# Two-layer self-attention convolution block with batch norm and pooled multi-head attention

A Trainium2 kernel in raw Bass, and a series of changes to it. Each change is traced through the code, then its result is given.

The kernel runs four 16 × 16 × 128 images through a spatial self-attention convolution with batch norm and ReLU, then through a second attention layer with eight heads over average-pooled keys and values, and adds the residual. The sync queue issues four loads in all and one store per image, and the Tensor, Scalar, Vector and Pool engines each run their own unrolled list of calls, with image b's second layer interleaved with the first layer of images b + 1 and b + 2. Eight PSUM banks are shared over time: bk_fg holds the f and g projections and later the output projection, bk_y the values and the convolution, bk_q the queries and then o_ps, bk_k the keys and values, and four banks the two score matrices and their transposes. Per-image SBUF buffers carry an image index and are not reused across images. All order between engines comes from semaphores, most with counts that grow by a fixed amount per image, such as f_kept, q_turned, v_kept, o_kept and res_kept.

## The inputs

The reference program's inputs, by name, type and shape:

~~~text
x: float32 [4, 16, 16, 128]
L0_conv_wf: float32 [128, 16]
L0_conv_bf: float32 [16]
L0_conv_wg: float32 [128, 16]
L0_conv_bg: float32 [16]
L0_conv_wh: float32 [128, 64]
L0_conv_bh: float32 [64]
L0_conv_wo: float32 [64, 128]
L0_conv_bo: float32 [128]
L0_conv_gamma: float32 [1]
L0_conv_wc: float32 [256, 128]
L0_conv_bc: float32 [128]
L0_conv_bn_scale: float32 [128]
L0_conv_bn_bias: float32 [128]
L0_conv_bn_mean: float32 [128]
L0_conv_bn_var: float32 [128]
L1_conv_w_q: float32 [128, 128]
L1_conv_b_q: float32 [128]
L1_conv_w_k: float32 [128, 128]
L1_conv_b_k: float32 [128]
L1_conv_w_v: float32 [128, 128]
L1_conv_b_v: float32 [128]
L1_conv_w_o: float32 [128, 128]
L1_conv_b_o: float32 [128]
~~~

## The kernel

This version passes the check below.

~~~python
from contextlib import ExitStack
import numpy as np
import concourse.bass as bass
from concourse import mybir
ALU = mybir.AluOpType
ACT = mybir.ActivationFunctionType
F32 = mybir.dt.float32
AX = mybir.AxisListType
P = 128
B, H, W, C = 4, 16, 16, 128
N = H * W
T = N // P
D0 = C // 8
DH = C // 2
HEADS, D = 8, 16
HALF, J = 2, 4
G = C // D
I, E = 4, 2
PIX = N // HEADS
PH, PW = H // 2, W // 2
POOLED = PH * PW
PP = POOLED // HEADS
M = G * PP
Q = 32
VW = D + 1
EPS = 1e-3
WARM = 5
TEMP = float(np.sqrt(D))
FIRST = {"wfg": 48, "bf": 1, "bg": 1, "var": 1, "x0": N}
PREP = {"wo_t": DH, "wc1": C, "wc2": C, "wh_t": C, "gamma": 1, "bc": 1, "bo": 1, "bh": 1, "bn_scale": 1,
        "bn_bias": 1, "bn_mean": 1, "ident": P}
KV = 2 * E * D + D
LATE = {"wkv": G * KV, "wq": C, "wo1": C, "bq": I, "bk": M, "bv": D, "inv_count": POOLED, "bo1": 1}
def columns(fields):
    at, out = 0, {}
    for name, width in fields.items():
        out[name] = slice(at, at + width)
        at += width
    return out, at
def build(nc, first_d, x_d, prep_d, late_d, out_t):
    with ExitStack() as ctx:
        def sb(name, *shape):
            return ctx.enter_context(nc.sbuf_tensor(name, [P, *shape], F32))
        def bank(name):
            return ctx.enter_context(nc.psum_tensor(name, [P, 512], F32))
        def sem(name):
            return ctx.enter_context(nc.semaphore(name))
        at_f, n_f = columns(FIRST)
        at_p, n_p = columns(PREP)
        at_l, n_l = columns(LATE)
        first, prep, late = sb("first", n_f), sb("prep", n_p), sb("late", n_l)
        def f_(name, rows=slice(0, P)):
            return first[rows, at_f[name]]
        def p_(name, rows=slice(0, P)):
            return prep[rows, at_p[name]]
        def l_(name, rows=slice(0, P)):
            return late[rows, at_l[name]]
        ident = p_("ident")
        x_rest = sb("x_rest", B - 1, N)
        f = sb("f", B, N)
        g = sb("g", B, N)
        wow = sb("wow", C)
        w3 = sb("w3", C)
        wsum = sb("wsum", C)
        var_eps, neg_half, rstd, bn_scale, bn_const, bn_mid, bn_bias = (
            sb(n, 1) for n in ("var_eps", "neg_half", "rstd", "bn_scale", "bn_const", "bn_mid", "bn_bias"))
        val0 = sb("val0", B, T, C)
        nmax0, sum0, rsum0 = sb("nmax0", B, T), sb("sum0", B, T), sb("rsum0", B, T)
        p0 = sb("p0", B, T, N)
        p0n = sb("p0n", B, T, N)
        pt0 = sb("pt0", B, T, T, P)
        y = sb("y", B, H + 1, W)
        xp_sum = sb("xp_sum", B, PH, PW)
        xp = sb("xp", B, POOLED)
        q_raw = sb("q_raw", B, N)
        q_heads = sb("q_heads", B, HALF, I, PIX)
        k_rows = sb("k_rows", B, HALF, J, M)
        k_heads = sb("k_heads", B, HALF, E, J, M)
        v_t = sb("v_t", B, HEADS, M)
        v_heads = sb("v_heads", B, HEADS // 2, 2, VW)
        max1 = sb("max1", B, HALF, E * J)
        d1 = sb("d1", B, HALF, E * J, M)
        p1 = sb("p1", B, HALF, E * J * M)
        pt1 = sb("pt1", B, HALF, 4, P)
        rsum1 = sb("rsum1", B, HALF * E * J)
        o_rows = sb("o_rows", B, HALF, J, E, D)
        o_cols = sb("o_cols", B, N)
        res = sb("res", B, N)
        warm, warm_exp = sb("warm", P), sb("warm_exp", 1)
        bk_fg, bk_y, bk_q, bk_k = bank("bk_fg"), bank("bk_y"), bank("bk_q"), bank("bk_k")
        bk_s0 = [bank("bk_s0a"), bank("bk_s0b")]
        bk_s1 = [bank("bk_s1a"), bank("bk_s1b")]
        wow_at, w3_at, c_at = slice(0, C), slice(C, 2 * C), slice(2 * C, 2 * C + 1)
        v0_ps = bk_y[:, 0:T * C]
        v1_ps = bk_y[:, 448:512]
        o_ps = bk_q[:, 0:HALF * E * J * VW]
        V0 = 2 * E * D
        first_in, x_in, prep_in, late_in = sem("first_in"), sem("x_in"), sem("prep_in"), sem("late_in")
        warm_clear, fg_clear, y_clear, k_clear, v_clear, v_ones = (
            sem("warm_clear"), sem("fg_clear"), sem("y_clear"), sem("k_clear"), sem("v_clear"), sem("v_ones"))
        wsum_made, wow_ps, wow_kept, w3_ps, w3_kept, c_kept = (
            sem("wsum_made"), sem("wow_ps"), sem("wow_kept"), sem("w3_ps"), sem("w3_kept"), sem("c_kept"))
        rstd_inputs, rstd_ready, bn_ready, dve_step = sem("rstd_inputs"), sem("rstd_ready"), sem("bn_ready"), sem("dve_step")
        fg_ps, f_kept, g_dve, g_act = sem("fg_ps"), sem("f_kept"), sem("g_dve"), sem("g_act")
        v0_done, v0_kept = sem("v0_done"), sem("v0_kept")
        s0_ps, max0_ready, exp0_done = sem("s0_ps"), sem("max0_ready"), sem("exp0_done")
        rsum0_ready, p0_dve, p0_pool = sem("rsum0_ready"), sem("p0_dve"), sem("p0_pool")
        pt0_ps, pt0_kept, y_ps, y_kept = sem("pt0_ps"), sem("pt0_kept"), sem("y_ps"), sem("y_kept")
        pooled, q_ps, q_turned, q_kept = sem("pooled"), sem("q_ps"), sem("q_turned"), sem("q_kept")
        kv_ps, k_biased, k_dve, k_act, vt_kept, v_ps_done, v_kept = (
            sem("kv_ps"), sem("k_biased"), sem("k_dve"), sem("k_act"), sem("vt_kept"), sem("v_ps_done"),
            sem("v_kept"))
        s1_ps, sub1_done, exp1_done, pt1_ps, pt1_kept, o_ps_done = (
            sem("s1_ps"), sem("sub1_done"), sem("exp1_done"), sem("pt1_ps"), sem("pt1_kept"), sem("o_ps_done"))
        o_kept, o_turned, res_ps, res_kept, stored = (sem("o_kept"), sem("o_turned"), sem("res_ps"),
                                                      sem("res_kept"), sem("stored"))
        def image(b):
            return f_("x0") if b == 0 else x_rest[:, b - 1, :]
        BLOCKS = [(e, j) for e in range(E) for j in range(J)]
        ACT_BLOCKS = 4
        DVE_IMAGES = 1
        def spread_block(b, e, j):
            return (k_heads[j * Q:(j + 1) * Q, b, :, e, j, :], k_rows[e * Q:(e + 1) * Q, b, :, j, :])
        block = ctx.enter_context(nc.Block())
        @block.sync
        def _(sp):
            sp.dma_start(first[:], first_d).then_inc(first_in, 16)
            sp.dma_start(prep[:], prep_d).then_inc(prep_in, 16)
            sp.dma_start(x_rest[:].rearrange("c b n -> c (b n)"), x_d).then_inc(x_in, 16)
            sp.dma_start(late[:], late_d).then_inc(late_in, 16)
            for b in range(B):
                sp.wait_ge(res_kept, b + 1)
                sp.dma_start(out_t[:, b * N:(b + 1) * N], res[:, b, :]).then_inc(stored, 16)
            sp.wait_ge(stored, 16 * B)
        @block.gpsimd
        def _(pool):
            nc.gpsimd.memset(f[:], 0.0).then_inc(fg_clear, 1)
            nc.gpsimd.memset(g[:], 0.0).then_inc(fg_clear, 1)
            nc.gpsimd.memset(neg_half[:], -0.5).then_inc(rstd_inputs, 1)
            pool.wait_ge(first_in, 16)
            nc.gpsimd.tensor_scalar(var_eps[:], f_("var"), EPS, None, ALU.add).then_inc(rstd_inputs, 1)
            pool.wait_ge(rstd_inputs, 2)
            nc.gpsimd.tensor_tensor(rstd[:], var_eps[:], neg_half[:], ALU.pow).then_inc(rstd_ready, 1)
            pool.wait_ge(prep_in, 16)
            nc.gpsimd.tensor_tensor(wsum[:], p_("wc1"), p_("wc2"), ALU.add).then_inc(wsum_made, 1)
            nc.gpsimd.memset(y[:, :, H, :], 0.0).then_inc(y_clear, 1)
            nc.gpsimd.memset(k_heads[:], 0.0).then_inc(k_clear, 1)
            nc.gpsimd.memset(v_heads[:], 0.0).then_inc(v_clear, 1)
            pool.wait_ge(v_clear, 1)
            for s in range(2):
                nc.gpsimd.memset(v_heads[64 * s:64 * s + 64, :, :, s, D:VW], 1.0).then_inc(v_ones, 1)
            pool.wait_ge(v_ones, 2)
            def norm_0(b, t):
                pool.wait_ge(rsum0_ready, T * (b - DVE_IMAGES) + t + 1)
                nc.gpsimd.tensor_tensor(p0n[:, b, t, :], p0[:, b, t, :], rsum0[:, b, t:t + 1].to_broadcast([P, N]),
                                        ALU.mult).then_inc(p0_pool, 1)
            def bias_q(b):
                if b == 0:
                    pool.wait_ge(late_in, 16)
                pool.wait_ge(q_turned, b + 1)
                nc.gpsimd.tensor_tensor(q_heads[:, b], q_raw[:, b, :].rearrange("c (s i p) -> c s i p", s=HALF, i=I),
                                        l_("bq").unsqueeze(1).unsqueeze(3).to_broadcast([P, HALF, I, PIX]),
                                        ALU.add).then_inc(q_kept, 1)
            for b in range(B):
                if b + 1 < B:
                    norm_0(b + 1, 0)
                    norm_0(b + 1, 1)
                bias_q(b)
        @block.tensor
        def _(pe):
            mm, turn = nc.tensor.matmul, nc.tensor.transpose
            def project_fg(b):
                pe.wait_ge(x_in if b else first_in, 16)
                if b >= 1:
                    pe.wait_ge(f_kept, b)
                    wait_g(b)
                if b >= 3:
                    pe.wait_ge(res_kept, b - 2)
                mm(bk_fg[0:48, 0:N], f_("wfg"), image(b), start=True, stop=True).then_inc(fg_ps, 1)
            def wait_g(images):
                pe.wait_ge(g_dve, min(images, DVE_IMAGES))
                if images > DVE_IMAGES:
                    pe.wait_ge(g_act, images - DVE_IMAGES)
            def weights_1():
                pe.wait_ge(prep_in, 16)
                mm(bk_y[0:DH, wow_at], p_("wo_t"), p_("wc1"), start=True, stop=True).then_inc(wow_ps, 1)
            def weights_2():
                pe.wait_ge(wow_kept, 1)
                mm(bk_y[:, w3_at], p_("wh_t", slice(0, DH)), wow[0:DH, :], start=True, stop=True)
                mm(bk_y[:, c_at], p_("wc1"), p_("bo"), start=True, stop=False)
                mm(bk_y[:, c_at], wow[0:DH, :], p_("bh", slice(0, DH)), start=False, stop=True).then_inc(w3_ps, 1)
            def values_0(b):
                if b == 0:
                    pe.wait_ge(w3_kept, 1)
                    pe.wait_ge(c_kept, 1)
                else:
                    pe.wait_ge(y_kept, b)
                for t in range(T):
                    last = mm(v0_ps[:, t * C:(t + 1) * C], image(b)[:, t * P:(t + 1) * P], w3[:], start=True, stop=True)
                last.then_inc(v0_done, 1)
            def scores_0(b, t):
                if t == 0:
                    if b == 0:
                        pe.wait_ge(fg_clear, 2)
                    pe.wait_ge(f_kept, b + 1)
                    wait_g(b + 1)
                if b >= 1:
                    pe.wait_ge(pt0_kept, T * (b - 1) + t + 1)
                mm(bk_s0[t][:, 0:N], g[:, b, t * P:(t + 1) * P], f[:, b, :], start=True, stop=True).then_inc(s0_ps, 1)
            def turn_0(b, t):
                if b == 0:
                    pe.wait_ge(prep_in, 16)
                if b < DVE_IMAGES:
                    pe.wait_ge(p0_dve, T * b + t + 1)
                else:
                    pe.wait_ge(p0_pool, T * (b - DVE_IMAGES) + t + 1)
                for m in range(T):
                    last = turn(bk_s0[t][:, m * P:(m + 1) * P], p0n[:, b, t, m * P:(m + 1) * P], ident)
                last.then_inc(pt0_ps, 1)
            def conv_0(b):
                if b == 0:
                    pe.wait_ge(wsum_made, 1)
                else:
                    pe.wait_ge(v_kept, 2 * b)
                pe.wait_ge(v0_kept, b + 1)
                mm(bk_y[:, 0:N], wsum[:], image(b), start=True, stop=False)
                pe.wait_ge(pt0_kept, T * (b + 1))
                for m in range(T):
                    last = mm(bk_y[:, 0:N].rearrange("c (t n) -> c t n", t=T), val0[:, b, m, :], pt0[:, b, :, m, :],
                              start=False, stop=(m == T - 1))
                last.then_inc(y_ps, 1)
            def queries(b):
                if b == 0:
                    pe.wait_ge(late_in, 16)
                if b >= 1:
                    pe.wait_ge(o_kept, HALF * b)
                pe.wait_ge(y_kept, b + 1)
                for s in range(HALF):
                    pixels = y[:, b, s * H // 2:(s + 1) * H // 2, :].rearrange("c h w -> c (h w)")
                    last = mm(bk_q[:, s * P:(s + 1) * P], pixels, l_("wq"), start=True, stop=True)
                last.then_inc(q_ps, 1)
            def keys_values(b):
                pe.wait_ge(pooled, b + 1)
                if b >= 1:
                    pe.wait_ge(k_biased, b)
                    pe.wait_ge(vt_kept, b)
                out = bk_k[0:KV, :].rearrange("c (h g p) -> c h g p", h=HEADS, g=G)
                for gk in range(G):
                    last = mm(out[:, :, gk, :], l_("wkv")[:, gk * KV:(gk + 1) * KV], xp[:, b, :], start=True, stop=True)
                last.then_inc(kv_ps, 1)
            def turn_values(b):
                pe.wait_ge(vt_kept, b + 1)
                pe.wait_ge(v0_kept, min(b + 2, B))
                pe.wait_ge(y_kept, b + 1)
                for k in range(HEADS // 2):
                    last = turn(v1_ps[:, k * D:(k + 1) * D],
                                v_t[V0:V0 + D, b, 2 * k:2 * k + 2, :].rearrange("c h m -> c (h m)"),
                                ident[V0:V0 + D, V0:V0 + D])
                last.then_inc(v_ps_done, 1)
            def scores_1(b, s):
                pe.wait_ge(q_kept, b + 1)
                pe.wait_ge(k_dve, b + 1)
                pe.wait_ge(k_act, b + 1)
                if b >= 1:
                    pe.wait_ge(pt1_kept, HALF * (b - 1) + s + 1)
                mm(bk_s1[s][:, :], q_heads[:, b, s].rearrange("c i p -> c (i p)"),
                   k_heads[:, b, s].rearrange("c e j m -> c (e j m)"), start=True, stop=True).then_inc(s1_ps, 1)
            def turn_1(b, s):
                pe.wait_ge(exp1_done, HALF * b + s + 1)
                for k in range(4):
                    last = turn(bk_s1[s][:, k * P:(k + 1) * P], p1[:, b, s, k * P:(k + 1) * P], ident)
                last.then_inc(pt1_ps, 1)
            def attend_1(b, s):
                pe.wait_ge(v_kept, 2 * (b + 1))
                pe.wait_ge(q_turned, b + 1)
                pe.wait_ge(pt1_kept, HALF * b + s + 1)
                for k in range(4):
                    at = (s * 4 + k) * 2 * VW
                    last = mm(o_ps[:, at:at + 2 * VW], pt1[:, b, s, k, :],
                              v_heads[:, b, s * 2 + k % 2].rearrange("m h v -> m (h v)"), start=True, stop=True)
                last.then_inc(o_ps_done, 1)
            def conv_1(b):
                pe.wait_ge(o_turned, b + 1)
                pe.wait_ge(f_kept, min(b + 3, B))
                wait_g(min(b + 3, B))
                if b >= 1:
                    pe.wait_ge(res_kept, b)
                mm(bk_fg[:, 0:N], l_("wo1"), o_cols[:, b, :], start=True, stop=True).then_inc(res_ps, 1)
            def warm_up():
                pe.wait_ge(warm_clear, 1)
                for _ in range(WARM):
                    mm(bk_k[:, 0:P], warm[:], warm[:], start=True, stop=True)
            warm_up()
            project_fg(0)
            weights_1()
            scores_0(0, 0)
            scores_0(0, 1)
            weights_2()
            values_0(0)
            turn_0(0, 0)
            turn_0(0, 1)
            project_fg(1)
            conv_0(0)
            scores_0(1, 0)
            scores_0(1, 1)
            values_0(1)
            for b in range(B):
                queries(b)
                keys_values(b)
                turn_values(b)
                if b >= 1:
                    conv_1(b - 1)
                if b + 1 < B:
                    turn_0(b + 1, 0)
                    turn_0(b + 1, 1)
                scores_1(b, 0)
                if b + 2 < B:
                    project_fg(b + 2)
                scores_1(b, 1)
                if b + 1 < B:
                    conv_0(b + 1)
                turn_1(b, 0)
                if b + 2 < B:
                    scores_0(b + 2, 0)
                    scores_0(b + 2, 1)
                    values_0(b + 2)
                turn_1(b, 1)
                attend_1(b, 0)
                attend_1(b, 1)
            conv_1(B - 1)
        @block.scalar
        def _(act):
            sc = nc.scalar
            def keep_f(b):
                act.wait_ge(fg_ps, b + 1)
                if b == 0:
                    act.wait_ge(fg_clear, 2)
                sc.activation(f[0:D0, b, :], bk_fg[0:D0, 0:N], ACT.Identity, bias=f_("bf", slice(0, D0))).then_inc(f_kept, 1)
            def keep_g(b):
                act.wait_ge(fg_ps, b + 1)
                sc.activation(g[0:D0, b, :], bk_fg[32:32 + D0, 0:N], ACT.Identity,
                              bias=f_("bg", slice(32, 32 + D0))).then_inc(g_act, 1)
            def keep_v0(b):
                act.wait_ge(v0_done, b + 1)
                sc.copy(val0[:, b].rearrange("m t c -> m (t c)"), v0_ps).then_inc(v0_kept, 1)
            def exp_0(b, t):
                act.wait_ge(max0_ready, T * b + t + 1)
                sc.activation(p0[:, b, t, :], bk_s0[t][:, 0:N], ACT.Exp, bias=nmax0[:, b, t:t + 1],
                              scale=1.0, accum_out=sum0[:, b, t:t + 1]).then_inc(exp0_done, 1)
            def keep_pt0(b, t):
                act.wait_ge(pt0_ps, T * b + t + 1)
                sc.copy(pt0[:, b, t].rearrange("m k n -> m (k n)"), bk_s0[t][:, 0:N]).then_inc(pt0_kept, 1)
            def norm_relu(b):
                act.wait_ge(y_ps, b + 1)
                if b == 0:
                    act.wait_ge(bn_ready, 1)
                sc.activation(y[:, b, 0:H, :].rearrange("c h w -> c (h w)"), bk_y[:, 0:N], ACT.Relu,
                              bias=bn_bias[:], scale=bn_scale[:]).then_inc(y_kept, 1)
            def keep_vt(b):
                act.wait_ge(kv_ps, b + 1)
                sc.copy(v_t[V0:V0 + D, b].rearrange("c h m -> c (h m)"), bk_k[V0:V0 + D, :]).then_inc(vt_kept, 1)
            def spread_keys(b):
                act.wait_ge(k_biased, b + 1)
                if b == 0:
                    act.wait_ge(k_clear, 1)
                for e, j in BLOCKS[:ACT_BLOCKS]:
                    last = sc.copy(*spread_block(b, e, j))
                last.then_inc(k_act, 1)
            def exp_1(b, s):
                act.wait_ge(sub1_done, HALF * b + s + 1)
                sc.activation(p1[:, b, s, :], d1[:, b, s].rearrange("n h m -> n (h m)"), ACT.Exp,
                              scale=1.0 / TEMP).then_inc(exp1_done, 1)
            def keep_pt1(b, s):
                act.wait_ge(pt1_ps, HALF * b + s + 1)
                sc.copy(pt1[:, b, s].rearrange("m k n -> m (k n)"), bk_s1[s][:, :]).then_inc(pt1_kept, 1)
            act.wait_ge(warm_clear, 1)
            sc.activation(warm_exp[:], warm[:, 0:1], ACT.Exp)
            keep_f(0)
            exp_0(0, 0)
            exp_0(0, 1)
            keep_v0(0)
            keep_pt0(0, 0)
            keep_pt0(0, 1)
            keep_f(1)
            keep_g(1)
            norm_relu(0)
            exp_0(1, 0)
            exp_0(1, 1)
            keep_v0(1)
            for b in range(B):
                keep_vt(b)
                spread_keys(b)
                if b + 1 < B:
                    keep_pt0(b + 1, 0)
                    keep_pt0(b + 1, 1)
                if b + 2 < B:
                    keep_f(b + 2)
                exp_1(b, 0)
                if b + 2 < B:
                    keep_g(b + 2)
                if b + 1 < B:
                    norm_relu(b + 1)
                exp_1(b, 1)
                keep_pt1(b, 0)
                if b + 2 < B:
                    exp_0(b + 2, 0)
                keep_pt1(b, 1)
                if b + 2 < B:
                    exp_0(b + 2, 1)
                    keep_v0(b + 2)
        @block.vector
        def _(dve):
            v = nc.vector
            steps = [0]
            def step(ins):
                steps[0] += 1
                ins.then_inc(dve_step, 1)
                dve.wait_ge(dve_step, steps[0])
            def keep_g(b):
                dve.wait_ge(fg_ps, b + 1)
                if b == 0:
                    dve.wait_ge(fg_clear, 2)
                v.tensor_scalar(g[0:D0, b, :], bk_fg[32:32 + D0, 0:N], f_("bg", slice(32, 32 + D0)), None,
                                ALU.add).then_inc(g_dve, 1)
            def max_0(b, t):
                dve.wait_ge(s0_ps, T * b + t + 1)
                v.tensor_reduce(nmax0[:, b, t:t + 1], bk_s0[t][:, 0:N], AX.X, ALU.max, negate=True).then_inc(max0_ready, 1)
            def norm_0(b, t):
                dve.wait_ge(exp0_done, T * b + t + 1)
                step(v.reciprocal(rsum0[:, b, t:t + 1], sum0[:, b, t:t + 1]))
                v.tensor_scalar(p0n[:, b, t, :], p0[:, b, t, :], rsum0[:, b, t:t + 1], None,
                                ALU.mult).then_inc(p0_dve, 1)
            def rsum_0(b, t):
                dve.wait_ge(exp0_done, T * b + t + 1)
                v.reciprocal(rsum0[:, b, t:t + 1], sum0[:, b, t:t + 1]).then_inc(rsum0_ready, 1)
            def pool_1(b):
                dve.wait_ge(y_kept, b + 1)
                if b == 0:
                    dve.wait_ge(y_clear, 1)
                v.tensor_reduce(xp_sum[:, b, :, 0:PW - 1], windows(y, b, 0, PW - 1, 3), AX.XY, ALU.add)
                step(v.tensor_reduce(xp_sum[:, b, :, PW - 1:PW], windows(y, b, PW - 1, 1, 2), AX.XY, ALU.add))
                v.tensor_tensor(xp[:, b, :], xp_sum[:, b].rearrange("c h w -> c (h w)"), l_("inv_count"),
                                ALU.mult).then_inc(pooled, 1)
            def turn_q(b):
                dve.wait_ge(q_ps, b + 1)
                v.transpose(q_raw[:, b, :], bk_q[:, 0:N]).then_inc(q_turned, 1)
            def bias_keys(b):
                dve.wait_ge(kv_ps, b + 1)
                step_k = v.tensor_tensor(
                    k_rows[0:V0, b].rearrange("c s j m -> c (s j) m"), bk_k[0:V0, :].rearrange("c (h m) -> c h m", m=M),
                    l_("bk", slice(0, V0)).unsqueeze(1).to_broadcast([V0, HEADS, M]), ALU.add)
                step_k.then_inc(k_biased, 1)
            def spread_keys(b):
                dve.wait_ge(k_biased, b + 1)
                if b == 0:
                    dve.wait_ge(k_clear, 1)
                for e, j in BLOCKS[ACT_BLOCKS:]:
                    last = v.tensor_copy(*spread_block(b, e, j))
                last.then_inc(k_dve, 1)
            def keep_v(b):
                dve.wait_ge(v_ps_done, b + 1)
                if b == 0:
                    dve.wait_ge(v_ones, 2)
                for s in range(2):
                    r = slice(64 * s, 64 * s + 64)
                    v.tensor_tensor(v_heads[r, b, :, s, 0:D], v1_ps[r, :].rearrange("m (k v) -> m k v", v=D),
                                    l_("bv", r).unsqueeze(1).to_broadcast([64, HEADS // 2, D]),
                                    ALU.add).then_inc(v_kept, 1)
            def max_sub_1(b, s):
                dve.wait_ge(s1_ps, HALF * b + s + 1)
                sc1 = bk_s1[s][:].rearrange("n (h m) -> n h m", m=M)
                step(v.tensor_reduce(max1[:, b, s, :], sc1, AX.X, ALU.max))
                v.tensor_tensor(d1[:, b, s], sc1, max1[:, b, s, :].unsqueeze(2).to_broadcast([P, E * J, M]),
                                ALU.subtract).then_inc(sub1_done, 1)
            def norm_1(b, s):
                dve.wait_ge(o_ps_done, HALF * b + s + 1)
                if s == 0:
                    dve.wait_ge(o_ps_done, HALF * (b + 1))
                o = o_ps.rearrange("n (s e j v) -> n s e j v", s=HALF, e=E, j=J)
                if s == 0:
                    step(v.reciprocal(rsum1[:, b, :], o_ps.rearrange("n (h v) -> n h v", v=VW)[:, :, D]))
                r = rsum1[:, b, :].rearrange("n (s e j) -> n s e j", s=HALF, e=E)
                v.tensor_tensor(o_rows[:, b, s].rearrange("n j e v -> n e j v"), o[:, s, :, :, 0:D],
                                r[:, s].unsqueeze(3).to_broadcast([P, E, J, D]), ALU.mult).then_inc(o_kept, 1)
            def turn_o(b):
                dve.wait_ge(o_kept, HALF * (b + 1))
                v.transpose(o_cols[:, b, :], o_rows[:, b].rearrange("n s j e v -> n (s j e v)")).then_inc(o_turned, 1)
            def result(b):
                dve.wait_ge(res_ps, b + 1)
                v.scalar_tensor_tensor(out=res[:, b, :], in0=bk_fg[:, 0:N], scalar=l_("bo1"),
                                       in1=y[:, b, 0:H, :].rearrange("c h w -> c (h w)"), op0=ALU.add,
                                       op1=ALU.add).then_inc(res_kept, 1)
            v.memset(warm[:], 0.0).then_inc(warm_clear, 1)
            keep_g(0)
            dve.wait_ge(wow_ps, 1)
            v.tensor_copy(wow[0:DH, :], bk_y[0:DH, wow_at]).then_inc(wow_kept, 1)
            dve.wait_ge(prep_in, 16)
            dve.wait_ge(rstd_ready, 1)
            v.tensor_tensor(bn_scale[:], rstd[:], p_("bn_scale"), ALU.mult)
            max_0(0, 0)
            max_0(0, 1)
            dve.wait_ge(w3_ps, 1)
            v.tensor_scalar(w3[:], bk_y[:, w3_at], p_("gamma"), None, ALU.mult).then_inc(w3_kept, 1)
            v.tensor_scalar(bn_const[:], bk_y[:, c_at], p_("gamma"), p_("bc"), ALU.mult, ALU.add).then_inc(c_kept, 1)
            norm_0(0, 0)
            norm_0(0, 1)
            dve.wait_ge(c_kept, 1)
            step(v.tensor_tensor(bn_mid[:], bn_const[:], p_("bn_mean"), ALU.subtract))
            v.tensor_scalar(bn_bias[:], bn_mid[:], bn_scale[:], p_("bn_bias"), ALU.mult, ALU.add).then_inc(bn_ready, 1)
            max_0(1, 0)
            dve.wait_ge(late_in, 16)
            for b in range(B):
                pool_1(b)
                if b + 1 < B:
                    max_0(b + 1, 1)
                    rsum_0(b + 1, 0)
                if b >= 1:
                    norm_1(b - 1, 0)
                    norm_1(b - 1, 1)
                    turn_o(b - 1)
                turn_q(b)
                if b + 1 < B:
                    rsum_0(b + 1, 1)
                bias_keys(b)
                spread_keys(b)
                if b >= 1:
                    result(b - 1)
                keep_v(b)
                max_sub_1(b, 0)
                max_sub_1(b, 1)
                if b + 2 < B:
                    max_0(b + 2, 0)
            norm_1(B - 1, 0)
            norm_1(B - 1, 1)
            turn_o(B - 1)
            result(B - 1)
def windows(y, b, at, n, wide):
    start = y[:, b, 0, 2 * at:2 * at + 1]
    return bass.AP(start.tensor, start.offset, [start.ap[0], (2 * W, PH), (2, n), (W, 3), (1, wide)])
_IN = ["first", "x_rest", "prep", "late"]
def packed(fields, given):
    at, n = columns(fields)
    out = np.zeros((P, n), np.float32)
    for name, a in given.items():
        out[:a.shape[0], at[name]] = a
    return out
def kernel(**inputs):
    import concourse.bacc as bacc
    from concourse.bass_utils import run_bass_kernel_spmd
    a = {k: np.asarray(v) for k, v in inputs.items()}
    l0 = {k[8:]: v for k, v in a.items() if k.startswith("L0_conv_")}
    l1 = {k[8:]: v for k, v in a.items() if k.startswith("L1_conv_")}
    def none(*shape):
        return np.zeros(shape, np.float32)
    def col(v):
        return v.reshape(-1, 1)
    sides = [np.array([3] * (n - 1) + [2]) for n in (PH, PW)]
    x_t = a["x"].reshape(B * N, C).T
    wk, wv = (l1[n].reshape(C, G, D) for n in ("w_k", "w_v"))
    bk = np.repeat(l1["b_k"].reshape(G, D).T, PP, 1)
    given = {
        "first": packed(FIRST, {
            "wfg": np.concatenate([l0["wf"], none(C, 32 - D0), l0["wg"]], 1), "bf": col(l0["bf"]),
            "bg": np.concatenate([none(32, 1), col(l0["bg"])]), "var": col(l0["bn_var"]), "x0": x_t[:, :N]}),
        "prep": packed(PREP, {
            "wo_t": l0["wo"].T, "wc1": l0["wc"][:C], "wc2": l0["wc"][C:], "wh_t": l0["wh"].T,
            "gamma": np.broadcast_to(l0["gamma"].reshape(1, 1), (P, 1)), "bc": col(l0["bc"]), "bo": col(l0["bo"]),
            "bh": col(l0["bh"]), "bn_scale": col(l0["bn_scale"]), "bn_bias": col(l0["bn_bias"]),
            "bn_mean": col(l0["bn_mean"]), "ident": np.eye(P, dtype=np.float32)}),
        "late": packed(LATE, {
            "wkv": np.concatenate([wk, none(C, G, D), none(C, G, D), wk, wv], 2).reshape(C, G * KV),
            "wq": l1["w_q"], "wo1": l1["w_o"], "bq": np.tile(l1["b_q"].reshape(I, E * D).T, (J, 1)),
            "bk": np.concatenate([bk, none(D, M), none(D, M), bk]),
            "bv": np.tile(np.repeat(l1["b_v"].reshape(G, D), PP, 0), (2, 1)),
            "inv_count": np.broadcast_to((1.0 / np.outer(*sides)).reshape(1, POOLED), (P, POOLED)),
            "bo1": col(l1["b_o"])}),
    }
    arrays = {**given, "x_rest": np.ascontiguousarray(x_t[:, N:])}
    nc = bacc.Bacc("TRN2", target_bir_lowering=False, num_devices=1)
    args = [nc.dram_tensor(f"in_{k}", arrays[k].shape, F32, kind="ExternalInput").ap() for k in _IN]
    out = nc.dram_tensor("out_t", (C, B * N), F32, kind="ExternalOutput").ap()
    build(nc, *args, out)
    r = run_bass_kernel_spmd(nc, [{f"in_{k}": arrays[k] for k in _IN}], core_ids=[0])
    return np.ascontiguousarray(r.results[0]["out_t"].T).reshape(B, H, W, C)
~~~

## The check

Each version is built for the chip and then run in the instruction-level simulator with its race detector on. The run must end, and the outputs must be finite and agree with the reference within bounds. A version can fail by a data race (a PSUM bank conflict among them), a semaphore race, a deadlock, NaN or inf, wrong values, a read of memory that it has not written, or a refusal by the build. The simulator fills memory that was never written with NaN and refuses most reads of bytes that still belong to an earlier tile.

## Change 1, to the kernel above

~~~diff
--- before.py
+++ after.py
@@ -272,7 +272,8 @@
                 last.then_inc(pt1_ps, 1)
             def attend_1(b, s):
                 pe.wait_ge(v_kept, 2 * (b + 1))
-                pe.wait_ge(q_turned, b + 1)
+                if b >= 1:
+                    pe.wait_ge(o_kept, HALF * b)
                 pe.wait_ge(pt1_kept, HALF * b + s + 1)
                 for k in range(4):
                     at = (s * 4 + k) * 2 * VW
@@ -281,10 +282,7 @@
                 last.then_inc(o_ps_done, 1)
             def conv_1(b):
                 pe.wait_ge(o_turned, b + 1)
-                pe.wait_ge(f_kept, min(b + 3, B))
-                wait_g(min(b + 3, B))
-                if b >= 1:
-                    pe.wait_ge(res_kept, b)
+                pe.wait_ge(q_turned, min(b + 2, B))
                 mm(bk_fg[:, 0:N], l_("wo1"), o_cols[:, b, :], start=True, stop=True).then_inc(res_ps, 1)
             def warm_up():
                 pe.wait_ge(warm_clear, 1)
~~~

The change makes attend_1 wait on o_kept in place of q_turned, and makes conv_1 wait on q_turned in place of f_kept, the g semaphores and res_kept. Two things are to be checked: whether turn_q(b) has read bk_q before attend_1(b, 0) writes o_ps there, and whether keep_f, keep_g and result have finished with bk_fg before each conv_1 writes it.

turn_q(b) reads bk_q and raises q_turned to b + 1. On Pool, bias_q(b) awaits that count and then raises q_kept, and scores_1(b, 0) awaits q_kept of b + 1 on Tensor ahead of attend_1(b, 0). The read is over before o_ps is written. The added wait, o_kept of HALF * b, was already passed by queries(b) in the same iteration.

conv_1(b) follows iteration b. For b of 0 and 1, scores_0(b + 2, 0) in iteration b awaited f_kept of b + 3 and wait_g(b + 3); after scores_0(3, 0) all four images are covered. result(b - 1) stands in Vector's iteration b, ahead of turn_o(b), and conv_1(b) awaits o_turned of b + 1. The Trainium skill's page "PSUM — Partial Sum Buffer" makes Vector's queue a strict FIFO, and between the two calls stand waits on dve_step and o_kept for later Vector ops to complete, so result has read bk_fg. The new count of q_turned comes from turn_q(b + 1), directly behind turn_o(b) and fed by queries(b + 1), which Tensor issued earlier; for b = 3 it is already met. No wait closes a circle.

Verdict: it passes the check.

Result: the version passed the check.

## Change 2, to the kernel above

~~~diff
--- before.py
+++ after.py
@@ -155,8 +155,6 @@
                 nc.gpsimd.tensor_tensor(p0n[:, b, t, :], p0[:, b, t, :], rsum0[:, b, t:t + 1].to_broadcast([P, N]),
                                         ALU.mult).then_inc(p0_pool, 1)
             def bias_q(b):
-                if b == 0:
-                    pool.wait_ge(late_in, 16)
                 pool.wait_ge(q_turned, b + 1)
                 nc.gpsimd.tensor_tensor(q_heads[:, b], q_raw[:, b, :].rearrange("c (s i p) -> c s i p", s=HALF, i=I),
                                         l_("bq").unsqueeze(1).unsqueeze(3).to_broadcast([P, HALF, I, PIX]),
~~~

The change removes Pool's wait on late_in before the first bias_q, so that bias_q waits on q_turned alone. Two things are to be checked: whether q_turned reaching 1 implies that the load of late has landed before bias_q reads bq, and whether no Pool instruction ahead of that point reads late.

turn_q(0), which brings q_turned to 1, stands in Vector's main loop, and ahead of that loop Vector executes `dve.wait_ge(late_in, 16)`. turn_q(0) also awaits q_ps of 1, raised by queries(0), and Tensor issues queries(0) only behind its own `pe.wait_ge(late_in, 16)`. A single load raises late_in, by 16, and the full 16 means that all of its data has landed. No instruction writes late again. So q_turned of 1 comes only after bq is in SBUF, and bias_q(0) awaits exactly that count before it reads bq.

Ahead of bias_q(0) Pool issues memsets, the tensor_scalar on var from first, the power that makes rstd, the sum of wc1 and wc2 from prep, and norm_0(1, 0) and norm_0(1, 1), which read p0 and rsum0. None of them goes through l_. bias_q for images 1 to 3 follows on the same queue with higher counts of q_turned. Taking a wait away adds no edge among the engines, so no circle can arise from it.

Verdict: it passes the check.

Result: the version passed the check.

## Change 3, on top of change 1

~~~diff
--- before.py
+++ after.py
@@ -87,13 +87,13 @@
         o_cols = sb("o_cols", B, N)
         res = sb("res", B, N)
         warm, warm_exp = sb("warm", P), sb("warm_exp", 1)
-        bk_fg, bk_y, bk_q, bk_k = bank("bk_fg"), bank("bk_y"), bank("bk_q"), bank("bk_k")
+        bk_fg, bk_y, bk_o, bk_k = bank("bk_fg"), bank("bk_y"), bank("bk_o"), bank("bk_k")
         bk_s0 = [bank("bk_s0a"), bank("bk_s0b")]
         bk_s1 = [bank("bk_s1a"), bank("bk_s1b")]
         wow_at, w3_at, c_at = slice(0, C), slice(C, 2 * C), slice(2 * C, 2 * C + 1)
         v0_ps = bk_y[:, 0:T * C]
         v1_ps = bk_y[:, 448:512]
-        o_ps = bk_q[:, 0:HALF * E * J * VW]
+        o_ps = bk_o[:, 0:HALF * E * J * VW]
         V0 = 2 * E * D
         first_in, x_in, prep_in, late_in = sem("first_in"), sem("x_in"), sem("prep_in"), sem("late_in")
         warm_clear, fg_clear, y_clear, k_clear, v_clear, v_ones = (
@@ -174,6 +174,8 @@
                 if b >= 1:
                     pe.wait_ge(f_kept, b)
                     wait_g(b)
+                if b >= 2:
+                    pe.wait_ge(q_turned, b - 1)
                 if b >= 3:
                     pe.wait_ge(res_kept, b - 2)
                 mm(bk_fg[0:48, 0:N], f_("wfg"), image(b), start=True, stop=True).then_inc(fg_ps, 1)
@@ -232,12 +234,14 @@
             def queries(b):
                 if b == 0:
                     pe.wait_ge(late_in, 16)
-                if b >= 1:
-                    pe.wait_ge(o_kept, HALF * b)
+                pe.wait_ge(f_kept, min(b + 2, B))
+                wait_g(min(b + 2, B))
+                if b >= 2:
+                    pe.wait_ge(res_kept, b - 1)
                 pe.wait_ge(y_kept, b + 1)
                 for s in range(HALF):
                     pixels = y[:, b, s * H // 2:(s + 1) * H // 2, :].rearrange("c h w -> c (h w)")
-                    last = mm(bk_q[:, s * P:(s + 1) * P], pixels, l_("wq"), start=True, stop=True)
+                    last = mm(bk_fg[:, s * P:(s + 1) * P], pixels, l_("wq"), start=True, stop=True)
                 last.then_inc(q_ps, 1)
             def keys_values(b):
                 pe.wait_ge(pooled, b + 1)
@@ -302,9 +306,9 @@
             scores_0(1, 0)
             scores_0(1, 1)
             values_0(1)
+            keys_values(0)
+            queries(0)
             for b in range(B):
-                queries(b)
-                keys_values(b)
                 turn_values(b)
                 if b >= 1:
                     conv_1(b - 1)
@@ -323,6 +327,9 @@
                     scores_0(b + 2, 1)
                     values_0(b + 2)
                 turn_1(b, 1)
+                if b + 1 < B:
+                    keys_values(b + 1)
+                    queries(b + 1)
                 attend_1(b, 0)
                 attend_1(b, 1)
             conv_1(B - 1)
@@ -386,8 +393,8 @@
             exp_0(1, 1)
             keep_v0(1)
             for b in range(B):
+                spread_keys(b)
                 keep_vt(b)
-                spread_keys(b)
                 if b + 1 < B:
                     keep_pt0(b + 1, 0)
                     keep_pt0(b + 1, 1)
@@ -441,7 +448,7 @@
                                 ALU.mult).then_inc(pooled, 1)
             def turn_q(b):
                 dve.wait_ge(q_ps, b + 1)
-                v.transpose(q_raw[:, b, :], bk_q[:, 0:N]).then_inc(q_turned, 1)
+                v.transpose(q_raw[:, b, :], bk_fg[:, 0:N]).then_inc(q_turned, 1)
             def bias_keys(b):
                 dve.wait_ge(kv_ps, b + 1)
                 step_k = v.tensor_tensor(
@@ -512,19 +519,19 @@
                 if b + 1 < B:
                     max_0(b + 1, 1)
                     rsum_0(b + 1, 0)
+                if b + 1 < B:
+                    rsum_0(b + 1, 1)
+                bias_keys(b)
+                turn_q(b)
+                spread_keys(b)
                 if b >= 1:
                     norm_1(b - 1, 0)
                     norm_1(b - 1, 1)
                     turn_o(b - 1)
-                turn_q(b)
-                if b + 1 < B:
-                    rsum_0(b + 1, 1)
-                bias_keys(b)
-                spread_keys(b)
-                if b >= 1:
-                    result(b - 1)
                 keep_v(b)
                 max_sub_1(b, 0)
+                if b >= 1:
+                    result(b - 1)
                 max_sub_1(b, 1)
                 if b + 2 < B:
                     max_0(b + 2, 0)
~~~

The change puts the queries in bk_fg, gives o_ps its own bank bk_o, and reorders calls on the Tensor, Scalar and Vector engines. Two things are to be checked: whether each write of bk_fg by project_fg, queries and conv_1 follows the last read of what it replaces, and whether the new call orders leave no cycle among the engines' waits.

Tensor writes bk_fg in the order project_fg(0), project_fg(1), queries(0), project_fg(2), queries(1), conv_1(0), project_fg(3), queries(2), conv_1(1), queries(3), conv_1(2), conv_1(3). queries(b) awaits f_kept and the g counts for min(b + 2, B) images, covering each projection ahead of it; queries(3) awaits res_kept of 2. project_fg(2) awaits q_turned of 1 and project_fg(3) res_kept of 1. conv_1(b) awaits q_turned of min(b + 2, B), so turn_q(b + 1) has read. Before conv_1(3), o_turned of 4 comes from turn_o(3), which on Vector's FIFO queue follows result(2) and a wait on o_kept for ops issued behind result(2).

Tensor issues keys_values(b + 1) and queries(b + 1) ahead of attend_1(b, 0). Their pooled count comes from pool_1(b + 1), which heads Vector's iteration b + 1, ahead of norm_1(b, 0). Their res_kept count comes from result(b - 1), which needs conv_1(b - 1) and, ahead of it, scores_1(b, 0), both issued earlier; scores_1(b, 1) is not needed. bias_keys(b) and turn_q(b) need only iteration b - 1 of Tensor, and Scalar's spread_keys(b) needs bias_keys(b). No circle closes.

Verdict: it passes the check.

Result: the version passed the check.

## Change 4, on top of change 3

~~~diff
--- before.py
+++ after.py
@@ -176,8 +176,6 @@
                     wait_g(b)
                 if b >= 2:
                     pe.wait_ge(q_turned, b - 1)
-                if b >= 3:
-                    pe.wait_ge(res_kept, b - 2)
                 mm(bk_fg[0:48, 0:N], f_("wfg"), image(b), start=True, stop=True).then_inc(fg_ps, 1)
             def wait_g(images):
                 pe.wait_ge(g_dve, min(images, DVE_IMAGES))
@@ -287,6 +285,8 @@
             def conv_1(b):
                 pe.wait_ge(o_turned, b + 1)
                 pe.wait_ge(q_turned, min(b + 2, B))
+                pe.wait_ge(f_kept, min(b + 3, B))
+                wait_g(min(b + 3, B))
                 mm(bk_fg[:, 0:N], l_("wo1"), o_cols[:, b, :], start=True, stop=True).then_inc(res_ps, 1)
             def warm_up():
                 pe.wait_ge(warm_clear, 1)
@@ -309,16 +309,16 @@
             keys_values(0)
             queries(0)
             for b in range(B):
-                turn_values(b)
-                if b >= 1:
-                    conv_1(b - 1)
                 if b + 1 < B:
                     turn_0(b + 1, 0)
                     turn_0(b + 1, 1)
                 scores_1(b, 0)
+                turn_values(b)
                 if b + 2 < B:
                     project_fg(b + 2)
                 scores_1(b, 1)
+                if b >= 1:
+                    conv_1(b - 1)
                 if b + 1 < B:
                     conv_0(b + 1)
                 turn_1(b, 0)
@@ -528,8 +528,8 @@
                     norm_1(b - 1, 0)
                     norm_1(b - 1, 1)
                     turn_o(b - 1)
+                max_sub_1(b, 0)
                 keep_v(b)
-                max_sub_1(b, 0)
                 if b >= 1:
                     result(b - 1)
                 max_sub_1(b, 1)
~~~

The change drops project_fg's wait on res_kept, adds f_kept and g waits to conv_1, and moves turn_values, conv_1 and max_sub_1(b, 0) within their loops. Two things are to be checked: whether result(b - 2) has read bk_fg before project_fg(b + 2) writes it, and whether keep_f(b + 2) and keep_g(b + 2) have read bk_fg before conv_1(b - 1) writes it.

project_fg(b + 2) runs in the loop for b of 0 and 1, and conv_1(b - 1) now stands behind it. Tensor therefore writes bk_fg as project_fg(2), queries(1), project_fg(3), conv_1(0), queries(2). No conv_1 precedes project_fg(3), so no result has a read pending there, and q_turned of 2 covers turn_q(1). The first place holds.

In iteration 1 Tensor issues project_fg(3), scores_1(1, 1), conv_1(0). conv_1(0) awaits f_kept of min(0 + 3, B) = 3 and g_act of 2, which images 0 to 2 supply; image 3 would make 4 and 3. Its o_turned of 1 and q_turned of 2 come from Vector calls that need nothing of keep_f(3). scores_1(1, 1) awaits k_act of 2 and pt1_kept of 2, and turn_values(1) awaits vt_kept of 2; Scalar issues all of these ahead of keep_f(3). keep_f(3) itself awaits only fg_ps of 4, from project_fg(3). So conv_1(0) can write all 128 partitions of bk_fg before or during keep_f(3)'s read of partitions 0 to 15: a data race. keep_g(3), later on Scalar, is equally open.

Verdict: it fails with a data race.

Result: the version failed with a data race.

~~~text
PsumBankConflict: PSUM bank conflict (core 0): Activation READ(bk_fg) and the earlier PE WRITE(bk_fg) both use PSUM bank 0, partitions 0-31, and nothing orders them: the earlier instruction is PE instruction #92 and engine Activation is only synchronized with PE instructions through #90. Two engines may not access one 2048-byte PSUM bank within the same 32-partition quadrant at the same time, reads included and whether or not their bytes overlap (here partitions 0-127 on PE and 0-15 on Activation): the bank is one single-ported RAM per partition and the hardware does not arbitrate. On trn2 the NEFF runs to completion and NRT reports TRAINIUM_NC_ERROR_TYPE_PSUM_COLLISION (NRT_EXEC_COMPLETED_WITH_ERR, code 1004), a colliding read can return corrupted data and a colliding Activation or DVE write is mostly dropped; measured for every pairing of a PE write, an Activation read or write and a DVE read or write in one block, clean across quadrants and across banks. Order the two with a semaphore wait, or put them on different banks. (neuron-cc's scheduler fences such pairs, in a pass concourse does not run; Tile serializes the accesses to each PSUM bank.)
[cut]
~~~

## Change 5, to the kernel above

~~~diff
--- before.py
+++ after.py
@@ -174,6 +174,8 @@
                 if b >= 1:
                     pe.wait_ge(f_kept, b)
                     wait_g(b)
+                if b >= 2:
+                    pe.wait_ge(q_turned, b - 1)
                 if b >= 3:
                     pe.wait_ge(res_kept, b - 2)
                 mm(bk_fg[0:48, 0:N], f_("wfg"), image(b), start=True, stop=True).then_inc(fg_ps, 1)
@@ -232,8 +234,10 @@
             def queries(b):
                 if b == 0:
                     pe.wait_ge(late_in, 16)
-                if b >= 1:
-                    pe.wait_ge(o_kept, HALF * b)
+                pe.wait_ge(f_kept, min(b + 2, B))
+                wait_g(min(b + 2, B))
+                if b >= 2:
+                    pe.wait_ge(res_kept, b - 1)
                 pe.wait_ge(y_kept, b + 1)
                 for s in range(HALF):
                     pixels = y[:, b, s * H // 2:(s + 1) * H // 2, :].rearrange("c h w -> c (h w)")
@@ -514,19 +518,19 @@
                 if b + 1 < B:
                     max_0(b + 1, 1)
                     rsum_0(b + 1, 0)
+                if b + 1 < B:
+                    rsum_0(b + 1, 1)
+                bias_keys(b)
+                turn_q(b)
+                spread_keys(b)
                 if b >= 1:
                     norm_1(b - 1, 0)
                     norm_1(b - 1, 1)
                     turn_o(b - 1)
-                turn_q(b)
-                if b + 1 < B:
-                    rsum_0(b + 1, 1)
-                bias_keys(b)
-                spread_keys(b)
-                if b >= 1:
-                    result(b - 1)
                 keep_v(b)
                 max_sub_1(b, 0)
+                if b >= 1:
+                    result(b - 1)
                 max_sub_1(b, 1)
                 if b + 2 < B:
                     max_0(b + 2, 0)
~~~

The change gives queries waits on f_kept, the g semaphores and res_kept in place of o_kept, adds a q_turned wait to project_fg, and reorders the Vector engine's loop. Two things are to be checked: whether norm_1(b - 1) has read o_ps before queries(b) writes bk_q, and whether result(b - 1) in its new place can be reached without a cycle of waits.

o_ps is bk_q[:, 0:272], and queries(b) writes bk_q[:, 0:256]. On Tensor queries(1) follows attend_1(0, 1). It awaits f_kept of 3, the g counts for three images and y_kept of 2, none of which follows norm_1(0, 0). On Vector, iteration 1 now runs turn_q(1) ahead of norm_1(0, 0), and turn_q(1) awaits q_ps of 2, which queries(1) raises when its write is done. norm_1(0, 0) thus always reads after the overwrite: ordered, so no race, but 256 of the 272 columns hold image 1's queries. The reciprocal into rsum1 takes columns 16, 33, up to 271, and 15 of those 16 are query values in place of softmax sums. Images 0, 1 and 2 are all normalised this way; only image 3 has no queries call between its attend_1 and its norm_1.

result(b - 1) awaits conv_1(b - 1), which needs turn_o(b - 1), earlier on Vector. max_sub_1(b, 0) ahead of it needs scores_1(b, 0), issued before project_fg(b + 2) awaits res_kept. No circle closes, and the run ends with wrong values.

Verdict: it gives wrong values.

Result: the version gave wrong values.

~~~text
output 0 (4, 16, 16, 128): relative error 2.189e+01 (under 2e-2 is asked for); farthest at (1, 5, 10, 66): 1084.5882568359375 for 0.5238613486289978
~~~

## Change 6, on top of change 3

~~~diff
--- before.py
+++ after.py
@@ -306,9 +306,9 @@
             scores_0(1, 0)
             scores_0(1, 1)
             values_0(1)
-            keys_values(0)
-            queries(0)
             for b in range(B):
+                queries(b)
+                keys_values(b)
                 turn_values(b)
                 if b >= 1:
                     conv_1(b - 1)
~~~

The change removes the calls keys_values(0) and queries(0) ahead of the loop and calls queries(b) and keys_values(b) at the head of each iteration, beside the calls for b + 1 near its end. Two things are to be checked: whether each count of q_ps and kv_ps stands for the image its waiter expects, and whether bk_fg and bk_k are free at each write.

queries(1) and keys_values(1) now run near the end of iteration 0 and again at the head of iteration 1, and images 2 and 3 likewise. q_ps is 1 after queries(0) and 2 and 3 after the two calls for image 1, so turn_q(2), awaiting 3, stands on image 1. kv_ps misplaces bias_keys(2) in the same way. turn_q(1), awaiting 2, does get its own image.

The first queries(1) releases turn_q(1) to read bk_fg on 128 partitions, columns 0 to 255. Behind that call Tensor issues attend_1(0, 0), attend_1(0, 1) and the second queries(1), which writes the same columns. It awaits f_kept of 3, the g counts for three images and y_kept of 2; attend_1(0, s) awaits v_kept of 2 and pt1_kept of image 0. None of these calls awaits q_turned of 2. Tensor can write bk_fg while Vector reads that bank: a data race, even though the values are the same. The second keys_values(1) is as open on bk_k, with k_biased of 1, but Tensor issues it after the second queries(1), and the miscounts need image 2.

Verdict: it fails with a data race.

Result: the version failed with a data race.

~~~text
PsumBankConflict: PSUM bank conflict (core 0): DVE READ(bk_fg) and the earlier PE WRITE(bk_fg) both use PSUM bank 0, partitions 0-31, and nothing orders them: the earlier instruction is PE instruction #82 and engine DVE is only synchronized with PE instructions through #72. Two engines may not access one 2048-byte PSUM bank within the same 32-partition quadrant at the same time, reads included and whether or not their bytes overlap (here partitions 0-127 on PE and 0-127 on DVE): the bank is one single-ported RAM per partition and the hardware does not arbitrate. On trn2 the NEFF runs to completion and NRT reports TRAINIUM_NC_ERROR_TYPE_PSUM_COLLISION (NRT_EXEC_COMPLETED_WITH_ERR, code 1004), a colliding read can return corrupted data and a colliding Activation or DVE write is mostly dropped; measured for every pairing of a PE write, an Activation read or write and a DVE read or write in one block, clean across quadrants and across banks. Order the two with a semaphore wait, or put them on different banks. (neuron-cc's scheduler fences such pairs, in a pass concourse does not run; Tile serializes the accesses to each PSUM bank.)
[cut]
~~~

## Change 7, on top of change 3

~~~diff
--- before.py
+++ after.py
@@ -176,8 +176,6 @@
                     wait_g(b)
                 if b >= 2:
                     pe.wait_ge(q_turned, b - 1)
-                if b >= 3:
-                    pe.wait_ge(res_kept, b - 2)
                 mm(bk_fg[0:48, 0:N], f_("wfg"), image(b), start=True, stop=True).then_inc(fg_ps, 1)
             def wait_g(images):
                 pe.wait_ge(g_dve, min(images, DVE_IMAGES))
@@ -276,8 +274,7 @@
                 last.then_inc(pt1_ps, 1)
             def attend_1(b, s):
                 pe.wait_ge(v_kept, 2 * (b + 1))
-                if b >= 1:
-                    pe.wait_ge(o_kept, HALF * b)
+                pe.wait_ge(q_turned, b + 1)
                 pe.wait_ge(pt1_kept, HALF * b + s + 1)
                 for k in range(4):
                     at = (s * 4 + k) * 2 * VW
@@ -287,6 +284,8 @@
             def conv_1(b):
                 pe.wait_ge(o_turned, b + 1)
                 pe.wait_ge(q_turned, min(b + 2, B))
+                pe.wait_ge(f_kept, min(b + 4, B))
+                wait_g(min(b + 4, B))
                 mm(bk_fg[:, 0:N], l_("wo1"), o_cols[:, b, :], start=True, stop=True).then_inc(res_ps, 1)
             def warm_up():
                 pe.wait_ge(warm_clear, 1)
@@ -309,16 +308,16 @@
             keys_values(0)
             queries(0)
             for b in range(B):
-                turn_values(b)
-                if b >= 1:
-                    conv_1(b - 1)
                 if b + 1 < B:
                     turn_0(b + 1, 0)
                     turn_0(b + 1, 1)
                 scores_1(b, 0)
+                turn_values(b)
                 if b + 2 < B:
                     project_fg(b + 2)
                 scores_1(b, 1)
+                if b >= 1:
+                    conv_1(b - 1)
                 if b + 1 < B:
                     conv_0(b + 1)
                 turn_1(b, 0)
@@ -528,8 +527,8 @@
                     norm_1(b - 1, 0)
                     norm_1(b - 1, 1)
                     turn_o(b - 1)
+                max_sub_1(b, 0)
                 keep_v(b)
-                max_sub_1(b, 0)
                 if b >= 1:
                     result(b - 1)
                 max_sub_1(b, 1)
~~~

The change drops a wait in project_fg, replaces one in attend_1 and adds f_kept and g waits to conv_1, and moves turn_values, conv_1 and max_sub_1(b, 0) within their loops. Two things are to be checked: whether norm_1(b - 1) has read bk_o before attend_1(b, 0) writes it, and whether keep_f(b + 2) and keep_g(b + 2) have read bk_fg before conv_1(b - 1) writes it.

norm_1(b - 1, 0) and norm_1(b - 1, 1) read bk_o and bring o_kept to 2 * b. turn_o(b - 1) awaits that count and raises o_turned to b. conv_1(b - 1) awaits o_turned of b, and Tensor issues it behind scores_1(b, 1) and ahead of attend_1(b, 0). So bk_o has been read when attend_1(b, 0) writes it.

From project_fg(2) on, Tensor writes bk_fg as queries(1), project_fg(3), conv_1(0), queries(2), conv_1(1), queries(3), conv_1(2), conv_1(3). conv_1(0) awaits f_kept of min(0 + 4, B) = 4 and g_act of 3, so keep_f(3) and keep_g(3) have read. No conv_1 precedes project_fg(3), and its q_turned of 2 covers turn_q(1). queries(2) and queries(3) await res_kept of 1 and 2, conv_1(1) and conv_1(2) q_turned of 3 and 4, and o_turned of 4 puts conv_1(3) behind result(2) on Vector's FIFO queue. keep_g(3) sits behind exp_1(1, 0), which needs max_sub_1(1, 0) and so scores_1(1, 0), issued earlier; result(0) comes later on Vector, so no circle closes.

Verdict: it passes the check.

Result: the version passed the check.

## Change 8, on top of change 3

~~~diff
--- before.py
+++ after.py
@@ -276,8 +276,7 @@
                 last.then_inc(pt1_ps, 1)
             def attend_1(b, s):
                 pe.wait_ge(v_kept, 2 * (b + 1))
-                if b >= 1:
-                    pe.wait_ge(o_kept, HALF * b)
+                pe.wait_ge(q_turned, b + 1)
                 pe.wait_ge(pt1_kept, HALF * b + s + 1)
                 for k in range(4):
                     at = (s * 4 + k) * 2 * VW
@@ -286,7 +285,10 @@
                 last.then_inc(o_ps_done, 1)
             def conv_1(b):
                 pe.wait_ge(o_turned, b + 1)
-                pe.wait_ge(q_turned, min(b + 2, B))
+                pe.wait_ge(f_kept, min(b + 3, B))
+                wait_g(min(b + 3, B))
+                if b >= 1:
+                    pe.wait_ge(res_kept, b)
                 mm(bk_fg[:, 0:N], l_("wo1"), o_cols[:, b, :], start=True, stop=True).then_inc(res_ps, 1)
             def warm_up():
                 pe.wait_ge(warm_clear, 1)
~~~

The change makes attend_1 wait on q_turned in place of o_kept, and makes conv_1 wait on f_kept, the g semaphores and res_kept in place of q_turned. Two things are to be checked: whether turn_q(b) has read the queries in bk_fg before conv_1(b - 1) overwrites them, and whether norm_1(b - 1) has read bk_o before attend_1(b, 0) writes it.

queries(b) fills bk_fg near the end of Tensor's iteration b - 1. turn_q(b) reads it in Vector's iteration b, ahead of norm_1(b - 1, 0), norm_1(b - 1, 1) and turn_o(b - 1). conv_1(b - 1) awaits o_turned of b, which turn_o(b - 1) raises. Vector's queue is a strict FIFO, and the step in norm_1 and turn_o's wait on o_kept, both for ops behind turn_q(b) to complete, lie between. So turn_q(b) has read before conv_1(b - 1) writes.

norm_1(b - 1, 0) and norm_1(b - 1, 1) bring o_kept to 2 * b; turn_o(b - 1) awaits that, and conv_1(b - 1), awaiting o_turned of b, precedes attend_1(b, 0) on Tensor. bk_o is free by then.

The new counts in conv_1(b - 1), f_kept and g for min(b + 2, B) images and res_kept of b - 1 from b = 2, were already awaited by queries(b). conv_1(3) awaits res_kept of 3, which result(2) gives from conv_1(2), issued earlier. attend_1's q_turned of b + 1 is already implied by q_kept in scores_1(b, 0). No circle closes.

Verdict: it passes the check.

Result: the version passed the check.
